# A change to a kernel

A Trainium2 kernel in raw Bass. Each change is traced through the code before it is run; then its result is given, and at the end why.

## The inputs

The reference program's inputs, by name, type and shape:

~~~text
L0_attn_hidden_states: float32 [4, 256, 512]
L0_attn_Wq: float32 [4096, 512]
L0_attn_Wk: float32 [1024, 512]
L0_attn_Wv: float32 [1024, 512]
L0_attn_Wo: float32 [512, 4096]
L0_attn_Wg: float32 [4096, 512]
L0_attn_Win: float32 [32, 512]
L0_attn_dt_bias: float32 [32]
L0_attn_A_log_bias: float32 [32]
L0_attn_gnorm_w: float32 [128]
L0_ffn_router_weight: float32 [64, 512]
L0_ffn_router_bias: float32 [64]
L0_ffn_expert_bias: float32 [64, 512]
L1_attn_in_proj_w: float32 [18560, 512]
L1_attn_conv_w: float32 [10240, 1, 4]
L1_attn_conv_b: float32 [10240]
L1_attn_dt_bias: float32 [128]
L1_attn_A_log: float32 [128]
L1_attn_D: float32 [128]
L1_attn_norm_w: float32 [8192]
L1_attn_out_proj_w: float32 [512, 8192]
L1_ffn_A: float32 [64, 16, 512]
L1_ffn_B: float32 [64, 512, 16]
L1_ffn_Wr: float32 [64, 512]
~~~

## The kernel

This version passes the check below. Parts that the changes do not touch are left out, as marked.

~~~python
from contextlib import ExitStack, contextmanager
import numpy as np
import concourse.bass as bass
from concourse import mybir
F32, F32R, BF16 = mybir.dt.float32, mybir.dt.float32r, mybir.dt.bfloat16
ALU = mybir.AluOpType
ACT = mybir.ActivationFunctionType
AX = mybir.AxisListType
ds = bass.ds
P = 128
NB, SEQ, HID = 4, 256, 512
TOK = NB * SEQ
NT = TOK // P
KC = HID // P
SLAB = 512
HALF = TOK // 2
EPS = 1e-5
HEAD = 32
H0, KV0, D0 = 32, 8, 128
REP0 = H0 // KV0
H1, P1, N1, G1 = 128, 64, 128, 8
INTER = H1 * P1
GH1 = H1 // G1
HH1 = GH1 // 2
NE = 64
# ... lines 26 to 43 left out
def joined(nc, K):
    with ExitStack() as K.mem:
        K.block = K.mem.enter_context(nc.Block())
        yield
class Core:
    pass
def build(nc, d, out):
    K = Core()
    with ExitStack() as ctx:
        K.sems = []
        def sem(name):
            s = ctx.enter_context(nc.semaphore(name))
            K.sems.append(s)
            return s
        def sb(name, shape, dt=F32):
            return ctx.enter_context(nc.sbuf_tensor(name, shape, dt))
        K.X = sb("X", [P, NT, HID])
        K.XTH = sb("XTH", [P, KC, TOK], F32R)
        K.XTL = sb("XTL", [P, KC, TOK], F32R)
        K.SH = [sb(f"slab_hi{i}", [P, KC, SLAB], F32R) for i in range(2)]
        K.SL = [sb(f"slab_lo{i}", [P, KC, SLAB], F32R) for i in range(2)]
        K.RAW = [sb(f"slab_raw{i}", [P, SLAB]) for i in range(KC)]
        K.ident = sb("ident", [P, P])
        K.st6 = sb("stats", [P, NT, 6])
        K.mv = sb("mean_var", [P, NT, 2])
        K.rstd = sb("rstd", [P, NT])
        K.mhalf = sb("minus_half", [P, NT])
        def bank(name):
            return ctx.enter_context(nc.psum_tensor(name, [P, SLAB], F32))
        K.PJ = [bank("proj0"), bank("proj1")]
        K.PT = bank("turned")
        K.PD = bank("decay")
        K.PY = bank("core_y")
        K.PO = bank("core_o")
        K.raw_loaded = [sem(f"raw_loaded{c}") for c in range(KC)]
        K.hi_done, K.lo_done = sem("hi_done"), sem("lo_done")
        K.unit_done = sem("unit_done")
        K.y_ready, K.turned = sem("y_ready"), sem("turned")
        K.ot_hi, K.ot_lo = sem("ot_hi"), sem("ot_lo")
        K.slab = K.unit = K.tile = 0
        S = {n: sem(n) for n in SEMS}
        K.S = S
# ... lines 86 to 106 stand in the diff
    + [f"{n}_{v}" for v in "01" for n in ("dt_ld", "dt_a", "dt_v", "dt_T", "dt_c", "dt_st")]
    + [f"{n}_{v}" for v in "01" for n in ("rt_ld", "rt_a", "rt_v", "rt_T", "rt_x", "rt_g")]
    + ["at_ld", "at_rows", "at_ra", "at_rope", "at_sum", "at_qh", "at_vT", "at_v", "at_vTT", "at_xc", "at_pair", "at_e", "at_m",
       "at_mask", "at_y", "at_th", "at_gate", "at_yg", "at_sq", "at_ss", "at_p", "at_x", "at_rl"]
    + ["bc_ld", "bc_w", "bc_a", "bc_tap", "bc_cm", "bc_st0", "bc_st1", "bc_st2", "bc_st3"]
    + ["mx_ld", "mx_bc", "mx_row0", "mx_row1", "mx_row2", "mx_row3", "mx_cut", "mx_a", "mx_tap", "mx_th", "mx_cm", "mx_hsT", "mx_pt", "mx_hs",
       "mx_pof", "mx_cb", "mx_bt", "mx_e", "mx_m", "mx_xc", "mx_hd", "mx_xd", "mx_y", "mx_yb",
       "mx_to", "mx_gth", "mx_gate", "mx_q", "mx_rs", "mx_acc0", "mx_acc1", "mx_x", "mx_p", "mx_sum", "mx_rl"]
    + ["ad_gate", "ad_st"]
)
def load_chunk(K, sp, n, c, src, width=SLAB):
    sp.wait_ge(K.lo_done, HEAD + KC * n + c - (KC - 1))
    sp.dma_start(K.RAW[c][:, 0:width], src).then_inc(K.raw_loaded[c], 16)
def split_hi(nc, K, act, n, par, c, last_unit, width=SLAB, scale=1.0):
# ... lines 121 to 127 left out
def split_lo(nc, K, dve, n, par, c, width=SLAB, scale=None):
# ... lines 129 to 135 left out
    op.then_inc(K.lo_done, 1)
def unit(nc, K, pe, par, parts, wait_slab=None, wait_tile=None):
    if wait_slab is not None:
        pe.wait_ge(K.lo_done, HEAD + KC * (wait_slab + 1))
    if wait_tile is not None:
        pe.wait_ge(K.ot_lo, HEAD + wait_tile + 1)
    to = K.PJ[par] if isinstance(par, int) else par
    for c in range(KC):
        ah, al, bh, bl = parts(c)
        nc.tensor.matmul(to[:, 0:bh.shape[-1]], al, bh, start=(c == 0), stop=False)
        nc.tensor.matmul(to[:, 0:bh.shape[-1]], ah, bl, start=False, stop=False)
        mm = nc.tensor.matmul(to[:, 0:bh.shape[-1]], ah, bh, start=False, stop=(c == KC - 1))
    mm.then_inc(K.unit_done, 1)
def channel_parts(K, slot, block, half):
    def parts(c):
        a, b = slice(block * P, block * P + P), slice(half * HALF, half * HALF + HALF)
        return K.SH[slot][:, c, a], K.SL[slot][:, c, a], K.XTH[:, c, b], K.XTL[:, c, b]
    return parts
# ... lines 154 to 162 left out
def turn_tile(nc, K, pe, m, src, free, count, bank=None):
# ... lines 164 to 169 left out
def tile_hi(nc, K, act, m, t, out_unit, bank=None):
# ... lines 171 to 174 left out
def tile_lo(nc, K, dve, m, t, bank=None):
# ... lines 176 to 180 left out
    S = K.S
# ... lines 182 to 217 left out
def norm_phase(nc, K, v, src, stats_made):
    S = K.S
    stats, aggr, rs, xn, xnT, xh, xl = (S[f"{n}_{v}"] for n in ("stats", "aggr", "rs", "xn", "xnT", "xh", "xl"))
    N, U = K.slab, K.unit
    mem = K.mem
# ... lines 223 to 225 left out
    block = K.block
# ... lines 227 to 314 left out
def decay_phase(nc, K, d, sums, dtk, turned):
    S = K.S
    ld, av, vv, tt, cc, st = (S[f"{n}_0"] for n in ("dt_ld", "dt_a", "dt_v", "dt_T", "dt_c", "dt_st"))
    N, U = K.slab, K.unit
    mem = K.mem
    def sb(name, shape, dt=F32):
        return mem.enter_context(nc.sbuf_tensor(f"{name}_0", shape, dt))
# ... lines 322 to 327 left out
    block = K.block
    @block.sync
    def _(sp):
# ... lines 331 to 334 left out
        for b in range(NB):
            sp.dma_start(sums[b].rearrange("c (h i) -> h c i", i=P),
                         G[b * H0:(b + 1) * H0, :].rearrange("h (c i) -> h c i", i=P)).then_inc(st, 16)
        sp.wait_ge(st, HEAD + 16 * NB)
    @block.tensor
    def _(pe):
        pe.wait_ge(S["xl_a"], HEAD + NT)
        for half in range(2):
            unit(nc, K, pe, half, channel_parts(K, N % 2, 0, half), wait_slab=N)
# ... lines 344 to 349 left out
    def _(act):
# ... lines 351 to 364 left out
        for k, (dst, bank, sign) in enumerate(((dtk, K.PT, 1.0), (turned[0], K.PD, 1.0), (turned[1], K.PO, -1.0))):
            act.wait_ge(tt, HEAD + k + 1)
            nc.scalar.activation(dst[:, :, :].rearrange("p (b i) h -> p i b h", i=2),
                                 bank[:, 0:2 * P].rearrange("p (i b h) -> p i b h", i=2, b=NB), ACT.Copy, scale=sign).then_inc(cc, 1)
# ... lines 369 to 401 left out
def attention_phase(nc, K, d, sums, dtk, upto, left):
    S = K.S
    N, U, T = K.slab, K.unit, K.tile
# ... lines 405 to 415 left out
    with ExitStack() as mem:
        def sb(name, shape, dt=F32):
            return mem.enter_context(nc.sbuf_tensor(f"at_{name}", shape, dt))
# ... lines 419 to 429 left out
        K.XTB = [PS[0], PS[1], PS[0], PS[1]]
# ... lines 431 to 434 left out
        GT = [sb(f"gate{i}", [P, SLAB]) for i in range(GRING)]
        SQ = [sb(f"sq{i}", [P, SLAB]) for i in range(2)]
        ss = [sb(f"ss{i}", [P, REP0]) for i in range(2)]
        rinv = [sb(f"rinv{i}", [P, REP0]) for i in range(2)]
        gnorm = sb("gnorm", [P, 1])
# ... lines 440 to 446 stand in the diff
            kind, i = units[s]
            return k[:, i * HALF:(i + 1) * HALF] if kind == "k" else q[:, i % 4, (i // 4) * HALF:(i // 4 + 1) * HALF]
        def load_slab(sp, n, kind, g, c):
            if kind == 0:
                load_chunk(K, sp, n, c, d["w_kv"][ds(g, 1), :, c, :].rearrange("g p n -> (g p) n"), 256)
            else:
                w = d[{1: "w_q", 2: "w_g", 3: "w_o"}[kind]]
                load_chunk(K, sp, n, c, w[ds(g, 1), :, c, :].rearrange("g p n -> (g p) n"))
        @block.sync
        def _(sp):
# ... lines 457 to 459 left out
            def round_(g, last):
# ... lines 461 to 466 left out
                for b in range(NB):
                    for it in range(2):
                        src = sums[b, it:it + 1, ds(REP0 * P * g, REP0 * P)].broadcast_to([P, REP0 * P])
                        sp.dma_start(GB[b][:, it, :, :].rearrange("p h n -> p (h n)"), src).then_inc(S["at_rows"], 16)
# ... lines 471 to 484 left out
        def _(pe):
# ... lines 486 to 494 left out
            def product(g, t):
# ... lines 496 to 508 left out
                mm.then_inc(S["at_y"], 1)
            def round_(g, last):
                n, m = N + 4 * g, T + NT * g
                for s, (kind, i) in enumerate(units):
                    if last:
                        for t in XT_AT.get(s, ()):
                            if t < 2:
                                pe.wait_ge(S["at_m"], HEAD + PAIRS * KV0)
# ... lines 517 to 544 left out
                    else:
                        pe.wait_ge(S["at_x"], HEAD + NT * g + pi + 1 - back)
                    slot, w = (N + slab_of[kind]) % 2, n + slab_of[kind]
                    if kind in "kv":
                        unit(nc, K, pe, s % 2, channel_parts(K, slot, int(kind == "v"), i), wait_slab=w)
                    elif kind == "q":
                        unit(nc, K, pe, s % 2, channel_parts(K, slot, i % 4, i // 4), wait_slab=w)
                    elif kind == "g":
                        unit(nc, K, pe, s % 2, token_parts(K, slot, i), wait_slab=w)
                    else:
                        unit(nc, K, pe, s % 2, output_parts(K, slot, i), wait_slab=w, wait_tile=m + i)
# ... lines 556 to 565 left out
        def _(act):
            act.wait_ge(S["at_ld"], HEAD + 48)
            def round_(g, last):
                n, u, m = N + 4 * g, U + SLOTS * g, T + NT * g
                for s, (kind, i) in enumerate(units):
# ... lines 571 to 582 left out
                    if r in YSLOT:
                        t = YSLOT.index(r)
                        act.wait_ge(S["at_y"], HEAD + NT * g + t + 1)
                        act.wait_ge(S["at_ss"], HEAD + NT * g + t - 1)
                        nc.scalar.activation(SQ[t % 2][:, :], K.PY[:, :], ACT.Square).then_inc(S["at_sq"], 1)
# ... lines 588 to 609 left out
                    if kind == "v":
                        act.wait_ge(K.unit_done, HEAD + u + s + 1)
                        act.wait_ge(S["at_vTT"], HEAD + 2 * g)
                        nc.scalar.activation(vT[:, i * HALF:(i + 1) * HALF], K.PJ[s % 2][:, :], ACT.Copy).then_inc(S["at_vT"], 1)
                    elif kind == "g":
                        act.wait_ge(K.unit_done, HEAD + u + s + 1)
                        act.wait_ge(K.turned, HEAD + m + before(i) + 1)
                        nc.scalar.activation(GT[i % GRING][:, :], K.PJ[s % 2][:, :], ACT.Tanh, scale=0.5).then_inc(S["at_th"], 1)
# ... lines 618 to 624 left out
        def _(dve):
            dve.wait_ge(S["at_ld"], HEAD + 48)
            def round_(g, last):
                n, u, m = N + 4 * g, U + SLOTS * g, T + NT * g
                for s, (kind, i) in enumerate(units):
# ... lines 630 to 671 left out
                    elif kind == "o":
                        dve.wait_ge(K.unit_done, HEAD + u + s + 1)
                        nc.vector.tensor_tensor(K.X[:, i, :], K.PJ[s % 2][:, :], K.X[:, i, :], ALU.add).then_inc(S["at_x"], 1)
                        if last:
                            dve.wait_ge(S["at_x"], HEAD + NT * g + i + 1)
                            stream_stats(nc, K, i, S["stats_b"])
                            tile_aggr(nc, K, dve, "b", i)
                    if last:
                        for t in XN_AT.get(s, ()):
                            if t == 0:
                                dve.wait_ge(S["at_rope"], HEAD + 10 * KV0)
# ... lines 683 to 688 left out
        def _(pool):
            def round_(g, last):
                m = T + NT * g
                for s, (kind, i) in enumerate(units):
# ... lines 693 to 715 left out
                    for t in range(NT):
                        if YSLOT[t] - 2 == r:
                            pool.wait_ge(S["at_v"], HEAD + 2 * g + t // 4 + 1)
                            pool.wait_ge(S["at_y"], HEAD + (NT * g + (t - 2 if t % 2 == 0 else t - 3)))
                            alone(pool)
                            nc.gpsimd.tensor_tensor(XC[t % 4][:, :, :], V[:, t:t + 1, :].broadcast_to([P, REP0, D0]),
                                                    bc(dtk[:, t, ds(REP0 * g, REP0)], [P, REP0, D0]), ALU.mult).then_inc(S["at_xc"], 1)
# ... lines 723 to 738 left out
def adapter_router(nc, K, d, block, mem, gates, room, XN, XTB, XT_PREV, room_read, room_reads):
    S = K.S
    av, vv, tt, xs = (S[f"{n}_1"] for n in ("rt_a", "rt_v", "rt_T", "rt_x"))
    N, U = K.slab, K.unit
    def sb(name, shape, dt=F32):
        return mem.enter_context(nc.sbuf_tensor(f"rt1_{name}", shape, dt))
# ... lines 745 to 753 left out
    def _(pe):
        for half in range(2):
            for t in (4 + 2 * half, 5 + 2 * half):
                tile_xt_turn(nc, K, pe, "d", t, XN[t % 4], XTB[t], XT_PREV[t])
            if half == 0:
                pe.wait_ge(S["mx_acc1"], HEAD + NT * G1 - 1)
                pe.wait_ge(S["xl_d"], HEAD + NT // 2)
            else:
                pe.wait_ge(S["mx_acc1"], HEAD + NT * G1)
                pe.wait_ge(S["xl_d"], HEAD + NT)
            unit(nc, K, pe, half, channel_parts(K, N % 2, 0, half), wait_slab=N)
# ... lines 765 to 770 left out
    def _(act):
        def scores(half):
            act.wait_ge(K.unit_done, HEAD + U + half + 1)
            nc.scalar.activation(scT[:, half * HALF:(half + 1) * HALF], K.PJ[half][:, :], ACT.Copy).then_inc(av, 1)
# ... lines 775 to 789 left out
    def _(dve):
# ... lines 791 to 825 left out
        step(nc.vector.tensor_tensor(gates, R1, bc(rs[:, :], [P, NT, NE]), ALU.mult))
    K.slab += 1
    K.unit += 2
def conv_start(nc, act, acc, bankp, cw3, cb, inc):
    nc.scalar.activation(acc[:, :], bankp[:, :], ACT.Identity, bias=cb, scale=cw3).then_inc(inc, 1)
def conv_taps(nc, dve, acc, bankp, taps, tap, count):
    a = acc[:, :].rearrange("p (b n) -> p b n", b=2)
    x = bankp[:, :].rearrange("p (b n) -> p b n", b=2)
    for k in range(1, 4):
        if k > 1:
# ... lines 836 to 841 stand in the diff
    DTS, BC = R + 1, R + 2
    u_dt = [U + 3, U + 8]
    mem = K.mem
    def u_bc(u):
        return U + 4 + u + (u >= 4)
    def sb(name, shape, dt=F32):
        return mem.enter_context(nc.sbuf_tensor(f"md_{name}", shape, dt))
    XNB, XNC = ([sb(f"xn{i}_{v}", [P, HID]) for i in range(4)] for v in "bc")
    ve = sb("var_eps", [P, NT])
    rbias, EB, scT = sb("router_bias", [P, 1]), sb("expert_bias", [P, HID]), sb("scores_T", [P, TOK])
    LG, E, R1, R2 = (sb(n, [P, NT, NE]) for n in ("scores", "exp", "rest", "rest2"))
# ... lines 853 to 859 left out
    acc = [sb(f"acc{i}", [P, HALF]) for i in range(4)]
    E0, E1 = (mem.enter_context(nc.psum_tensor(f"md_bank{i}", [P, SLAB], F32)) for i in range(2))
    block = K.block
    rld, rav, rvv, rtt, rxs, rgn = (S[f"{n}_0"] for n in ("rt_ld", "rt_a", "rt_v", "rt_T", "rt_x", "rt_g"))
    ld, av, vv, tt, cc, st = (S[f"{n}_1"] for n in ("dt_ld", "dt_a", "dt_v", "dt_T", "dt_c", "dt_st"))
    XTB = K.XTB[0:4] + [K.PY, K.PO, K.PD, K.PY]
    XTB_PREV = [0, 0, 0, 0, 4, 4, 4, 5]
    XTC = [E0, E1, K.PJ[0], K.PJ[1], K.PD, K.PT, K.PD, K.PT]
    XTC_PREV = [0, 0, 0, 0, 0, 0, 5, 6]
    SCB = [K.PT, E0]
    RTB = [E1, K.PJ[1]]
    MIX = [K.PY, K.PO, K.PD, K.PT]
    RING = [K.PJ[1], E0, E1, K.PY, K.PO, K.PJ[0]]
# ... lines 873 to 888 stand in the diff
        load(0)
        load(1)
        for u in range(32):
# ... lines 892 to 897 left out
            k = u // 8
            sp.dma_start(scratch[k * SLAB + (u % 4) * P:k * SLAB + (u % 4 + 1) * P, (u // 4 % 2) * HALF:(u // 4 % 2 + 1) * HALF],
                         acc[u % 4][:, :]).then_inc(S[f"bc_st{u % 4}"], 16)
# ... lines 901 to 906 stand in the diff
            tile_xt_turn(nc, K, pe, "b", t, XNB[t % 4], XTB[t], XTB_PREV[t])
        def turn_c(t):
            tile_xt_turn(nc, K, pe, "c", t, XNC[t % 4], XTC[t], XTC_PREV[t])
# ... lines 910 to 920 left out
        def mix(h):
            pe.wait_ge(rav, HEAD + (4, 12)[h])
            pe.wait_ge(rld, HEAD + 48)
            if h == 0:
                pe.wait_ge(S["xl_b"], HEAD + NT)
            for t in range(4 * h, 4 * h + 4):
                if h:
                    pe.wait_ge(rxs, HEAD + t - 3)
                rows = slice((t % 2) * NE, (t % 2 + 1) * NE)
                nc.tensor.matmul(MIX[t % 4][:, :], wT[rows, (t // 2) * P:(t // 2 + 1) * P], EB[rows, :],
                                 start=True, stop=True).then_inc(rtt, 1)
        def dt_unit(h):
# ... lines 933 to 935 left out
            unit(nc, K, pe, K.PJ[0], channel_parts(K, DTS % 2, 0, h), wait_slab=DTS)
        def turn(src, ready, bank, ats):
            pe.wait_ge(vv, HEAD + ready)
# ... lines 939 to 944 stand in the diff
        scores_turn(0)
        turn_b(6)
        turn_b(7)
        pe.wait_ge(S["xl_b"], HEAD + NT)
        unit(nc, K, pe, K.PJ[1], channel_parts(K, R % 2, 0, 1), wait_slab=R)
# ... lines 950 to 958 left out
        for u in range(32):
# ... lines 960 to 981 left out
            elif u >= 6:
                pe.wait_ge(S["bc_tap"], HEAD + 3 * (u - 5))
            unit(nc, K, pe, RING[u % 6], channel_parts(K, (BC + u // 8) % 2, u % 4, u // 4 % 2), wait_slab=BC + u // 8)
    @block.gpsimd
    def _(pool):
# ... lines 987 to 1017 left out
        def lows(n):
            for c in range(KC):
                pool.wait_ge(K.hi_done, HEAD + KC * n + c + 1)
                alone(pool)
                nc.gpsimd.tensor_tensor(K.SL[n % 2][:, c, :], K.RAW[c][:, :], K.SH[n % 2][:, c, :].bitcast(F32),
                                        ALU.subtract).then_inc(K.lo_done, 1)
# ... lines 1024 to 1044 left out
    def _(act):
# ... lines 1046 to 1049 left out
        def scores(h):
            act.wait_ge(K.unit_done, HEAD + U + h + 1)
            nc.scalar.activation(scT[:, h * HALF:(h + 1) * HALF], K.PJ[h][:, :], ACT.Identity, bias=rbias[:, :]).then_inc(rav, 1)
# ... lines 1053 to 1067 left out
        def z_half(h):
            act.wait_ge(K.unit_done, HEAD + u_dt[h])
            nc.scalar.activation(z[:, h * HALF:(h + 1) * HALF], K.PJ[0][:, :], ACT.Identity, bias=bias[:, :]).then_inc(av, 1)
# ... lines 1071 to 1074 left out
        act.wait_ge(rld, HEAD + 48)
# ... lines 1076 to 1095 left out
        for u in range(33):
# ... lines 1097 to 1106 left out
            if u < 32:
                act.wait_ge(K.unit_done, HEAD + u_bc(u))
                act.wait_ge(S[f"bc_st{u % 4}"], HEAD + 16 * (u // 4))
                blk = first_block + 4 * k + u % 4
                conv_start(nc, act, acc[u % 4], RING[u % 6], K.CW[:, blk:blk + 1, 3], K.CB[:, blk:blk + 1], S["bc_a"])
            if u > 0:
                act.wait_ge(S["bc_tap"], HEAD + 3 * u)
                nc.scalar.activation(acc[(u - 1) % 4][:, :], acc[(u - 1) % 4][:, :], ACT.Silu, scale=2.0).then_inc(S["bc_cm"], 1)
# ... lines 1115 to 1132 left out
            if u == R_AT:
                act.wait_ge(tt, HEAD + 5)
                nc.scalar.activation(to_end[:, :, :].rearrange("p b h -> p (b h)"), K.PT[:, :], ACT.Exp, scale=-1.0).then_inc(cc, 1)
                act.wait_ge(cc, HEAD + 4)
                nc.scalar.activation(from_start[:, :, :], upto[:, 1::2, :], ACT.Exp).then_inc(cc, 1)
    @block.vector
    def _(dve):
# ... lines 1140 to 1192 left out
        def taps(u):
            k = u // 8
            blk = first_block + 4 * k + u % 4
            dve.wait_ge(S["bc_a"], HEAD + u + 1)
            conv_taps(nc, dve, acc[u % 4], RING[u % 6], [K.CW[:, blk:blk + 1, i] for i in range(3)], S["bc_tap"], 3 * u)
# ... lines 1198 to 1220 left out
        nc.vector.tensor_scalar(K.CB[:, :], K.CB[:, :], 0.5, None, ALU.mult).then_inc(S["bc_w"], 1)
# ... lines 1222 to 1268 left out
def mixer_phase(nc, K, d, sums, scratch, dtk, upto, less, from_start, to_end, out):
    S = K.S
    N, U, T = K.slab, K.unit, K.tile
# ... lines 1272 to 1279 left out
    HW = HH1 * P1
    POOL_SILU = 6
    COLS = 4
    gain = 1.0 / (INTER // G1)
    XT_PREV = [0, 0, 0, 1, 2, 3, 4, 5]
    XN_AT = {OFF + 12: (0, 1), OFF + 13: (2, 3), OFF + 14: (4,), OFF + 15: (5,)}
    XT_AT = {OFF + 14: (0, 1), OFF + 15: (2, 3)}
# ... lines 1287 to 1299 stand in the diff
        CBM = sb("CBM", [P, NT, P])
        CBO = sb("CBO", [P, NB, P])
        acc = [sb(f"acc{i}", [P, HALF]) for i in range(3)]
        th = sb("th", [P, HALF])
        M = [sb(f"m{i}", [P, 4, P]) for i in range(4)]
        XCH = [sb(f"xch{i}", [P, HH1, P1]) for i in range(2)]
        XD = [sb(f"xd{i}", [P, HH1, P1]) for i in range(2)]
        TO = sb("to", [P, HW])
        HD = [sb(f"hd{i}", [P, HW]) for i in range(2)]
        acc.append(HD[1])
        TH = [th, TO]
# ... lines 1311 to 1323 stand in the diff
        def _(sp):
            def slab(q, j):
# ... lines 1326 to 1341 stand in the diff
                for s in range(2):
                    q = 2 * g + s
                    if s == 0:
                        sp.wait_ge(K.unit_done, HEAD + U + 2 * SLOTS * g)
                        sp.dma_start(BT[:, :], scratch[ds(g * P, P), :]).then_inc(S["mx_bc"], 16)
# ... lines 1347 to 1360 stand in the diff
            group(G1 - 1, True)
        @block.tensor
        def _(pe):
            def product(q, s, t):
# ... lines 1365 to 1368 left out
                if t == 0:
                    pe.wait_ge(S["mx_tap"], HEAD + 3 * NT * (q + 1))
                for h in range(HH1):
# ... lines 1372 to 1376 left out
                if t % 2:
                    pe.wait_ge(S["mx_xd"], HEAD + NB * q + b + 1)
                    pe.wait_ge(S["mx_to"], HEAD + NB * q + b)
                    nc.tensor.matmul(K.PO[:, :], CBO[:, b, :], XD[b % 2][:, :, :], start=True, stop=True).then_inc(S["mx_pof"], 1)
            def half(g, s, last):
                q = 2 * g + s
                n, m = N + 3 * q, T + NT * q
                for sl, (kind, i) in enumerate(units):
# ... lines 1385 to 1388 left out
                    if r in TURN:
                        t = TURN.index(r)
                        free, count = (K.ot_lo, m + t - 1) if t >= 2 else (S["mx_hs"], NT * q + 8)
                        if last and s == 1 and t == 7:
                            count = m + 7
# ... lines 1394 to 1399 stand in the diff
                        elif u >= 2:
                            pe.wait_ge(S["mx_hs"], HEAD + NT * q + u - 1)
                        for k in range(4):
                            tr = nc.tensor.transpose(TB[u % 2][:, k * P:(k + 1) * P], acc[u % 4][:, k * P:(k + 1) * P], K.ident[:, :])
                        tr.then_inc(S["mx_hsT"], 1)
                    if s == 0 and sl in (4, 6):
                        i4 = (sl - 4) // 2
                        pe.wait_ge(S["mx_bc"], HEAD + 32 * (g + 1))
                        if i4 == 0:
                            pe.wait_ge(S["mx_to"], HEAD + NB * q)
# ... lines 1410 to 1414 left out
                    if s == 0 and sl == 8:
                        pe.wait_ge(S["mx_cb"], HEAD + 2 * g + 2)
                        for b in range(NB):
                            mm = nc.tensor.matmul(K.PO[:, b * P:(b + 1) * P], BT[:, 2 * b * P:(2 * b + 1) * P],
                                                  CT[:, (2 * b + 1) * P:(2 * b + 2) * P], start=True, stop=True)
                        mm.then_inc(S["mx_a"], 1)
                    if r in YSLOT:
                        t = YSLOT.index(r)
# ... lines 1423 to 1428 stand in the diff
                    elif sl == 1:
                        pe.wait_ge(S["mx_m"], HEAD + 16 * q)
# ... lines 1431 to 1444 stand in the diff
                        unit(nc, K, pe, sl % 2, output_parts(K, slot, i), wait_slab=w, wait_tile=m + i)
            for g in range(G1):
                for s in range(2):
                    half(g, s, g == G1 - 1)
        def channel_scale(q, j, c):
# ... lines 1450 to 1455 stand in the diff
                n, u0, m = N + 3 * q, U + SLOTS * q, T + NT * q
                for sl, (kind, i) in enumerate(units):
                    r = sl - OFF
                    for j, c in split.get(sl, []):
                        w = channel_scale(q, j, c)
                        split_hi(nc, K, act, n + j, (N + s + j) % 2, c, u0 + ended[j], scale=1.0 if w is None else w,
                                 width=P if last and s == 1 and j == 3 else SLAB)
# ... lines 1463 to 1481 left out
                    if r in SCORE1:
# ... lines 1483 to 1485 left out
                        else:
                            act.wait_ge(S[f"mx_row{t % 4}"], HEAD + 32 * q + 32)
                        for k in range(2):
                            act.wait_ge(S["mx_m"], HEAD + 16 * q + 2 * t + k - 1)
                            if t == 0 and k == 1:
                                act.wait_ge(S["mx_tap"], HEAD + 3 * (NT * q + 5))
# ... lines 1492 to 1498 left out
                            if t >= 4:
                                rl.then_inc(S["mx_rl"], 1)
                                act.wait_ge(S["mx_rl"], HEAD + 8 * q + 2 * (t - 4) + k + 1)
                                ex = nc.scalar.activation(PD[k][:, :], PD[k][:, :], ACT.Exp, scale=-1.0)
                            ex.then_inc(S["mx_e"], 1)
# ... lines 1504 to 1506 left out
                    if kind == "x":
                        act.wait_ge(K.unit_done, HEAD + u0 + sl + 1)
                        act.wait_ge(S["mx_hsT"], HEAD + NT * q + max(sl - 3, 0))
                        if i == 3:
# ... lines 1511 to 1517 stand in the diff
                        nc.scalar.activation(GT[i % GRING][:, :], K.PJ[sl % 2][:, :], ACT.Tanh, scale=0.5).then_inc(S["mx_gth"], 1)
                    elif s == 0:
                        act.wait_ge(K.unit_done, HEAD + u0 + sl + 1)
                        act.wait_ge(S["mx_x"], HEAD + NT * g)
                        nc.scalar.activation(ACC[:, i, :], K.PJ[sl % 2][:, :], ACT.Copy).then_inc(S["mx_acc0"], 1)
                    if 1 <= sl < 9:
                        act.wait_ge(S["mx_tap"], HEAD + 3 * (NT * q + sl))
# ... lines 1525 to 1527 left out
                        if sl == 2:
                            act.wait_ge(S["mx_sum"], HEAD + NB * q)
                        nc.scalar.activation(TH[(sl - 1) % 2][:, :], acc[(sl - 1) % 4][:, :], ACT.Tanh).then_inc(S["mx_th"], 1)
            for g in range(G1):
                for s in range(2):
                    half(g, s, g == G1 - 1)
        @block.vector
        def _(dve):
            dve.wait_ge(S["mx_ld"], HEAD + 48)
            def half(g, s, last):
                q = 2 * g + s
                n, u0, m = N + 3 * q, U + SLOTS * q, T + NT * q
                for sl, (kind, i) in enumerate(units):
                    r = sl - OFF
                    for j, c in split.get(sl, []):
                        split_lo(nc, K, dve, n + j, (N + s + j) % 2, c, scale=channel_scale(q, j, c),
                                 width=P if last and s == 1 and j == 3 else SLAB)
# ... lines 1545 to 1547 left out
                    if s == 0 and sl in (4, 6):
                        i4 = (sl - 4) // 2
                        dve.wait_ge(S["mx_a"], HEAD + 3 * g + i4 + 1)
                        nc.vector.tensor_tensor(CBM[:, 4 * i4:4 * i4 + 4, :], K.PO[:, :].rearrange("p (t n) -> p t n", t=4),
                                                tri[:, :].unsqueeze(1).broadcast_to([P, 4, P]), ALU.mult).then_inc(S["mx_cb"], 1)
                    if r in YSLOT:
# ... lines 1554 to 1557 left out
                        nc.vector.tensor_tensor(HD[t % 2][:, :], K.PY[:, :], HD[t % 2][:, :], ALU.add).then_inc(S["mx_yb"], 1)
                        if t % 2:
                            dve.wait_ge(S["mx_pof"], HEAD + NB * q + b + 1)
# ... lines 1561 to 1563 left out
                            nc.vector.tensor_tensor(TO[:, :].rearrange("p (h n) -> p h n", h=HH1), K.PO[:, :].rearrange("p (h n) -> p h n", h=HH1),
                                                    bc(from_start[:, b, ds(HH1 * q, HH1)], [P, HH1, P1]), ALU.mult).then_inc(S["mx_to"], 1)
                    if r in SCORE1:
                        t = SCORE1.index(r)
                        for k in range(2):
                            dve.wait_ge(S["mx_e"], HEAD + 16 * q + 2 * t + k + 1)
                            dve.wait_ge(S["mx_y"], HEAD + NT * q + t - 1)
                            nc.vector.tensor_tensor(M[(2 * t + k) % 4][:, :, :], PD[k][:, :].rearrange("p (h n) -> p h n", h=4),
                                                    CBM[:, t:t + 1, :].broadcast_to([P, 4, P]), ALU.mult).then_inc(S["mx_m"], 1)
# ... lines 1573 to 1579 stand in the diff
                        a = acc[(sl - 1) % 4][:, :]
                        nc.vector.scalar_tensor_tensor(a, TH[(sl - 1) % 2][:, :], 1.0, a, ALU.add, ALU.mult).then_inc(S["mx_cm"], 1)
                    if last and s == 1:
                        for t in XT_AT.get(sl, ()):
                            tile_xt_lo(nc, K, dve, "d", t, XTB[t])
                    if kind == "g":
                        dve.wait_ge(S["mx_gth"], HEAD + NT * q + i + 1)
                        nc.vector.scalar_tensor_tensor(GT[i % GRING][:, :], GT[i % GRING][:, :], 1.0, K.PJ[sl % 2][:, :],
                                                       ALU.add, ALU.mult).then_inc(S["mx_gate"], 1)
                    elif kind == "o" and s == 1:
                        dve.wait_ge(K.unit_done, HEAD + u0 + sl + 1)
                        dve.wait_ge(S["mx_acc0"], HEAD + NT * g + i + 1)
                        nc.vector.tensor_tensor(ACC[:, i, :], K.PJ[sl % 2][:, :], ACC[:, i, :], ALU.add).then_inc(S["mx_acc1"], 1)
# ... lines 1593 to 1600 left out
                    if last and s == 1:
                        for t in XN_AT.get(sl, ()):
                            if t == 0:
                                dve.wait_ge(S["mx_bt"], HEAD + G1)
# ... lines 1605 to 1609 left out
        def _(pool):
            pool.wait_ge(S["mx_ld"], HEAD + 48)
            def half(g, s, last):
# ... lines 1613 to 1615 left out
                for sl in range(SLOTS):
                    r = sl - OFF
                    if sl == 0:
                        for t in range(4):
                            pool.wait_ge(S[f"mx_row{t}"], HEAD + 32 * q + 16)
# ... lines 1621 to 1623 left out
                    if 1 <= sl < 1 + POOL_SILU:
                        pool.wait_ge(S["mx_th"], HEAD + NT * q + sl)
                        alone(pool)
                        a = acc[(sl - 1) % 4][:, :]
# ... lines 1628 to 1632 left out
                    if last and s == 1 and sl == OFF + 12:
                        tiles_rstd(nc, K, pool, "d", 0, ve)
                    if r in SCORE1:
# ... lines 1636 to 1641 stand in the diff
                    if r in YSLOT:
                        t = YSLOT.index(r)
                        b = t // 2
                        pool.wait_ge(S["mx_yb"], HEAD + NT * q + t + 1)
                        if t % 2:
                            pool.wait_ge(S["mx_to"], HEAD + NB * q + b + 1)
                            alone(pool)
                            nc.gpsimd.tensor_tensor(HD[t % 2][:, :], HD[t % 2][:, :], TO[:, :], ALU.add).then_inc(S["mx_sum"], 1)
                            pool.wait_ge(S["mx_sum"], HEAD + NB * q + b + 1)
# ... lines 1651 to 1665 left out
                    if r in SCORE1:
# ... lines 1667 to 1669 left out
                        if t % 2 == 0:
                            pool.wait_ge(S["mx_xc"], HEAD + NT * q + t + 1)
                            pool.wait_ge(S["mx_pof"], HEAD + NB * q + b - 1)
# ... lines 1673 to 1697 left out
def adapter_phase(nc, K, d, gates, out, block, GT, first_banks):
    S = K.S
    N, U, T = K.slab, K.unit, K.tile
# ... lines 1701 to 1717 left out
    def _(pe):
        for h in range(2):
            n, m = N + 2 * h, T + NT * h
            order = ORDER_AD[h]
            for s, (kind, i) in enumerate(order):
# ... lines 1723 to 1725 left out
                if h == 0 and s == 0:
                    pe.wait_ge(S["mx_yb"], HEAD + 2 * NT * G1)
# ... lines 1728 to 1736 left out
                if kind == "g":
                    unit(nc, K, pe, bank(h, s), token_parts(K, N % 2, i), wait_slab=n)
                else:
                    unit(nc, K, pe, bank(h, s), output_parts(K, (N + 1) % 2, i), wait_slab=n + 1, wait_tile=m + i)
# ... lines 1741 to 1757 left out
    def _(dve):
        dve.wait_ge(S["mx_q"], HEAD + 2 * NT * G1)
# ... lines 1760 to 1786 left out
def layout(a):
# ... lines 1788 to 1794 left out
    return {
# ... lines 1796 to 1802 left out
        "w_dt0": np.tile(narrow(a["L0_attn_Win"]), (1, 1, P // H0)), "dt_bias0": np.tile(a["L0_attn_dt_bias"], P // H0).reshape(-1, 1),
# ... lines 1804 to 1817 left out
    sb = B.transpose(0, 2, 1).reshape(2, KC, P, HID).transpose(0, 2, 1, 3)
# ... lines 1819 to 1829 left out
~~~

## The check

Each version is built for the chip and then run in the instruction-level simulator with its race detector on. The run must end, and the outputs must be finite and agree with the reference within bounds. A version can fail by a data race, a semaphore race, a deadlock, NaN or inf, wrong values, a read of memory that it has not written, or a refusal by the build. The simulator fills memory that was never written with NaN and refuses most reads of bytes that still belong to an earlier tile.

## Change 1, to the kernel above

~~~diff
--- before.py
+++ after.py
@@ -86,21 +86,25 @@
         setup_phase(nc, K, d)
         sums = [nc.dram_tensor(f"sums{i}", s, F32, kind="Internal").ap() for i, s in enumerate(((NB, 2, H0 * P), (NT, P * P)))]
         bc_scratch = nc.dram_tensor("bc_scratch", (2 * G1 * N1, TOK), F32, kind="Internal").ap()
-        with ExitStack() as mem:
-            dt0, upto0, left0 = (mem.enter_context(nc.sbuf_tensor(n, [P, NT, H0], F32)) for n in ("dt0", "upto_sum0", "to_last0"))
-            with joined(nc, K):
-                norm_phase(nc, K, "a", d["w_dt0"], False)
-                decay_phase(nc, K, d, sums[0], dt0, [upto0, left0])
-            attention_phase(nc, K, d, sums[0], dt0, upto0, left0)
-        with ExitStack() as mem:
-            dt1, upto1, less1 = (mem.enter_context(nc.sbuf_tensor(n, [P, NT, P], F32)) for n in ("dt1", "upto_sum1", "less_sum1"))
-            from_start = mem.enter_context(nc.sbuf_tensor("from_start", [P, NB, P], F32))
-            to_end = mem.enter_context(nc.sbuf_tensor("to_end", [P, NB, P], F32))
-            K.CW = mem.enter_context(nc.sbuf_tensor("conv_w", [P, (INTER + 2 * G1 * N1) // P, 4], F32))
-            K.CB = mem.enter_context(nc.sbuf_tensor("conv_b", [P, (INTER + 2 * G1 * N1) // P], F32))
-            with joined(nc, K):
-                middle_phase(nc, K, d, sums[1], dt1, upto1, less1, from_start, to_end, bc_scratch)
-            mixer_phase(nc, K, d, sums[1], bc_scratch, dt1, upto1, less1, from_start, to_end, out)
+        with nc.Block() as K.block:
+            with ExitStack() as mem:
+                dt0, upto0, left0 = (mem.enter_context(nc.sbuf_tensor(n, [P, NT, H0], F32)) for n in ("dt0", "upto_sum0", "to_last0"))
+                with ExitStack() as K.mem:
+                    norm_phase(nc, K, "a", d["w_dt0"], False)
+                    decay_phase(nc, K, d, sums[0], dt0, [upto0, left0])
+                attention_phase(nc, K, d, sums[0], dt0, upto0, left0)
+            with ExitStack() as mem:
+                dt1, upto1, less1 = (mem.enter_context(nc.sbuf_tensor(n, [P, NT, P], F32)) for n in ("dt1", "upto_sum1", "less_sum1"))
+                from_start = mem.enter_context(nc.sbuf_tensor("from_start", [P, NB, P], F32))
+                to_end = mem.enter_context(nc.sbuf_tensor("to_end", [P, NB, P], F32))
+                K.CW = mem.enter_context(nc.sbuf_tensor("conv_w", [P, (INTER + 2 * G1 * N1) // P, 4], F32))
+                K.CB = mem.enter_context(nc.sbuf_tensor("conv_b", [P, (INTER + 2 * G1 * N1) // P], F32))
+                K.GB = [mem.enter_context(nc.sbuf_tensor(f"mx_g_all{i}", [P, HH1, P], F32)) for i in range(4)]
+                K.tri = mem.enter_context(nc.sbuf_tensor("mx_tri", [P, P], F32))
+                K.DB, K.NW = (mem.enter_context(nc.sbuf_tensor(f"mx_{n}", [P, w], F32)) for n, w in (("DB", H1), ("NW", INTER // P)))
+                with ExitStack() as K.mem:
+                    middle_phase(nc, K, d, sums[1], dt1, upto1, less1, from_start, to_end, bc_scratch)
+                mixer_phase(nc, K, d, sums[1], bc_scratch, dt1, upto1, less1, from_start, to_end, out)
 SEMS = (
     ["loaded", "loaded2"]
     + [f"{n}_{v}" for v in "abcd" for n in ("stats", "aggr", "rs", "xn", "xnT", "xh", "xl")]
@@ -440,7 +444,7 @@
         K.OTH = [sb(f"oth{i}", [P, KC, P], F32R) for i in range(2)]
         K.OTL = [sb(f"otl{i}", [P, KC, P], F32R) for i in range(2)]
         GB = [sb(f"g_all{b}", [P, 2, REP0, P]) for b in range(NB)]
-        block = mem.enter_context(nc.Block())
+        block = K.block
         def rotation(s):
             return s if s < 2 else s - 2
         def rotated(s, k, q):
@@ -836,6 +840,10 @@
             dve.wait_ge(tap, HEAD + count + k - 1)
         nc.vector.scalar_tensor_tensor(a[:, :, k:], x[:, :, 0:SEQ - k], taps[3 - k], a[:, :, k:],
                                        ALU.mult, ALU.add).then_inc(tap, 1)
+def row_load(K, sp, sums, q, t):
+    sp.wait_ge(K.S["mx_e"], HEAD + 16 * q + 2 * t - 6)
+    sp.dma_start(K.GB[t % 4][:, :, :].rearrange("p h n -> p (h n)"), sums[t:t + 1, ds(HH1 * P * q, HH1 * P)]
+                 .broadcast_to([P, HH1 * P])).then_inc(K.S[f"mx_row{t % 4}"], 16)
 def middle_phase(nc, K, d, sums, dtk, upto, less, from_start, to_end, scratch):
     S = K.S
     R, U = K.slab, K.unit
@@ -873,16 +881,19 @@
     STEPS = 9
     DT_READY, G_READY, R_READY = 8, 10, 11
     first_block = INTER // P
-    SCAN_AT, Q_AT, G_AT, R_AT, STORE_AT = 14, 18, 22, 26, 15
+    SCAN_AT, Q_AT, G_AT, R_AT, STORE_AT = 14, 18, 24, 28, 15
+    ROWS_AT = 24
     @block.sync
     def _(sp):
+        sp.wait_ge(S["at_y"], HEAD + NT * KV0)
         sp.dma_start(rbias[:, :], d["router_bias"]).then_inc(rld, 16)
-        for i in range(2):
-            sp.dma_start(EB[i * NE:(i + 1) * NE, :], d["expert_bias"]).then_inc(rld, 16)
         sp.dma_start(bias[:, :], d["dt_bias1"]).then_inc(ld, 16)
         sp.dma_start(alog[:, :], d["a_log1"]).then_inc(ld, 16)
         sp.dma_start(K.CW[:, :, :], d["conv_w"]).then_inc(S["bc_ld"], 16)
         sp.dma_start(K.CB[:, :], d["conv_b"]).then_inc(S["bc_ld"], 16)
+        sp.wait_ge(S["xnT_b"], HEAD + 4)
+        for i in range(2):
+            sp.dma_start(EB[i * NE:(i + 1) * NE, :], d["expert_bias"]).then_inc(rld, 16)
         def load(k):
             for c in range(KC):
                 load_chunk(K, sp, BC + k, c, d["w_bc"][k, :, c, :])
@@ -901,6 +912,13 @@
             if u == STORE_AT:
                 sp.wait_ge(vv, HEAD + G_READY)
                 sp.dma_start(sums.rearrange("t (h i) -> h t i", i=P), G[:, :].rearrange("h (t i) -> h t i", i=P)).then_inc(st, 16)
+            if u == ROWS_AT:
+                sp.dma_start(K.tri[:, :], d["tri"]).then_inc(S["mx_ld"], 16)
+                sp.dma_start(K.DB[:, :], d["D"]).then_inc(S["mx_ld"], 16)
+                sp.dma_start(K.NW[:, :], d["norm_w"]).then_inc(S["mx_ld"], 16)
+                sp.wait_ge(st, HEAD + 16)
+                for t in range(4):
+                    row_load(K, sp, sums, 0, t)
     @block.tensor
     def _(pe):
         def turn_b(t):
@@ -939,6 +957,8 @@
             for i, at in enumerate(ats):
                 tr = nc.tensor.transpose(bank[:, i * P:(i + 1) * P], src[:, at * P:(at + 1) * P], K.ident[:, :])
             tr.then_inc(tt, 1)
+        pe.wait_ge(S["at_x"], HEAD + NT * KV0 - 1)
+        pe.wait_ge(S["xl_b"], HEAD + 4)
         unit(nc, K, pe, K.PJ[0], channel_parts(K, R % 2, 0, 0), wait_slab=R)
         turn_b(4)
         turn_b(5)
@@ -1287,13 +1307,16 @@
     with ExitStack() as mem:
         def sb(name, shape, dt=F32):
             return mem.enter_context(nc.sbuf_tensor(f"mx_{name}", shape, dt))
+        PX = mem.enter_context(nc.psum_tensor("mx_normed", [P, SLAB], F32))
         PD = [K.PD, mem.enter_context(nc.psum_tensor("mx_decay1", [P, SLAB], F32))]
-        PX = mem.enter_context(nc.psum_tensor("mx_normed", [P, SLAB], F32))
         TB = [K.PT, PX]
         def turned_in(last, s, t):
             return K.PT if last and s == 1 and t == 7 else TB[t % 2]
         XTB = [PX, PD[0], PD[1], PX, PD[0], PD[1], PX, PD[0]]
-        XB = [K.PJ[0], PD[1], K.PJ[1], K.PY, PD[1], K.PJ[0], K.PJ[1], K.PY]
+        XB_FIRST = [PD[1], K.PJ[0], K.PJ[1], K.PY, PD[1], K.PJ[0], K.PJ[1], K.PY]
+        XB_LATER = [K.PJ[0], PD[1], K.PJ[1], K.PY, PD[1], K.PJ[0], K.PJ[1], K.PY]
+        def xb(q, i):
+            return (XB_LATER if q else XB_FIRST)[i]
         HS = sb("HS", [P, NT, HW])
         ACC = sb("ACC", [P, NT, HID])
         BT, CT = sb("BT", [P, TOK]), sb("CT", [P, TOK])
@@ -1311,13 +1334,11 @@
         GT = [sb(f"gate{i}", [P, SLAB]) for i in range(GRING)]
         K.OTH = [sb(f"oth{i}", [P, KC, P], F32R) for i in range(2)]
         K.OTL = [sb(f"otl{i}", [P, KC, P], F32R) for i in range(2)]
-        GB = [sb(f"g_all{i}", [P, HH1, P]) for i in range(4)]
-        tri = sb("tri", [P, P])
-        DB, NW = sb("DB", [P, H1]), sb("NW", [P, INTER // P])
+        GB, tri, DB, NW = K.GB, K.tri, K.DB, K.NW
         SSQ, ms, R1 = sb("ssq", [P, 2, NT]), sb("ms", [P, NT]), sb("r1", [P, NT])
         ve = sb("var_eps", [P, NT])
         XN = [x[:, i * SLAB:(i + 1) * SLAB] for x in (BT, CT) for i in range(2)]
-        block = mem.enter_context(nc.Block())
+        block = K.block
         def whole(ap):
             return ap.rearrange("g p n -> (g p) n")
         @block.sync
@@ -1326,16 +1347,6 @@
                 w = d[("w_x", "w_gate", "w_out")[j % 3]]
                 for c in range(KC):
                     load_chunk(K, sp, N + 3 * q + j, c, whole(w[ds(q + j // 3, 1), :, c, :]))
-            def row_load(q, t):
-                sp.wait_ge(S["mx_e"], HEAD + 16 * q + 2 * t - 6)
-                sp.dma_start(GB[t % 4][:, :, :].rearrange("p h n -> p (h n)"), sums[t:t + 1, ds(HH1 * P * q, HH1 * P)]
-                             .broadcast_to([P, HH1 * P])).then_inc(S[f"mx_row{t % 4}"], 16)
-            sp.dma_start(tri[:, :], d["tri"]).then_inc(S["mx_ld"], 16)
-            sp.dma_start(DB[:, :], d["D"]).then_inc(S["mx_ld"], 16)
-            sp.dma_start(NW[:, :], d["norm_w"]).then_inc(S["mx_ld"], 16)
-            sp.wait_ge(S["dt_st_1"], HEAD + 16)
-            for t in range(4):
-                row_load(0, t)
             for k in range(4):
                 sp.wait_ge(S[f"bc_st{k}"], HEAD + 16 * 8)
             def group(g, last):
@@ -1347,14 +1358,14 @@
                         sp.dma_start(CT[:, :], scratch[ds(g * P + G1 * N1, P), :]).then_inc(S["mx_bc"], 16)
                     slab(q, 2)
                     for t in range(4, NT):
-                        row_load(q, t)
+                        row_load(K, sp, sums, q, t)
                     if last and s == 1:
                         for c in range(KC):
                             load_chunk(K, sp, N + 3 * q + 3, c, d["w_r1"][:, c, :], P)
                     else:
                         slab(q, 3)
                         for t in range(4):
-                            row_load(q + 1, t)
+                            row_load(K, sp, sums, q + 1, t)
                         slab(q, 4)
             with sp.Fori(0, G1 - 1) as g:
                 group(g, False)
@@ -1394,6 +1405,8 @@
                         turn_tile(nc, K, pe, m + t, GT[t % GRING], free, count, turned_in(last, s, t))
                     if 4 <= sl < 12:
                         u = sl - 4
+                        if q == 0 and u == 0:
+                            pe.wait_ge(S["dt_c_1"], HEAD + 6)
                         pe.wait_ge(S["mx_cm"], HEAD + NT * q + u + 1)
                         if u == 0:
                             pe.wait_ge(K.ot_lo, HEAD + m)
@@ -1423,6 +1436,8 @@
                         if s == 0 and t == 0:
                             pe.wait_ge(S["mx_bt"], HEAD + g + 1)
                         product(q, s, t)
+                    if q == 0 and sl < 4:
+                        pe.wait_ge(S["bc_tap"], HEAD + 3 * (27, 30, 31, 32)[sl])
                     pk, pi = units[sl - 2]
                     if sl in (0, 2):
                         pe.wait_ge(S["mx_acc1" if s == 0 else "mx_acc0"], HEAD + (NT * g + (7 if sl == 0 else 8) - (NT if s == 0 else 0)))
@@ -1431,14 +1446,14 @@
                     elif sl == 3:
                         pe.wait_ge(S["mx_yb"], HEAD + NT * q)
                     elif sl < 10:
-                        pe.wait_ge(S["mx_tap"], HEAD + 3 * (NT * q + (1, 0, 2, 3, 5, 6)[sl - 4] + 1))
+                        pe.wait_ge(S["mx_tap"], HEAD + 3 * (NT * q + (int(q > 0), int(q == 0), 2, 3, 5, 6)[sl - 4] + 1))
                     elif pk == "g":
                         pe.wait_ge(S["mx_gate"], HEAD + NT * q + pi + 1)
                     else:
                         pe.wait_ge(S["mx_acc0" if s == 0 else "mx_acc1"], HEAD + NT * g + pi + 1)
                     slot, w = (N + s + slab_of[kind]) % 2, n + slab_of[kind]
                     if kind == "x":
-                        unit(nc, K, pe, XB[i], channel_parts(K, slot, i % 4, i // 4), wait_slab=w)
+                        unit(nc, K, pe, xb(q, i), channel_parts(K, slot, i % 4, i // 4), wait_slab=w)
                     elif kind == "g":
                         unit(nc, K, pe, sl % 2, token_parts(K, slot, i), wait_slab=w)
                     else:
@@ -1450,6 +1465,7 @@
             return NW[:, ds(4 * q + c, 1)] if j == 2 else None
         @block.scalar
         def _(act):
+            act.wait_ge(S["dt_st_1"], HEAD + 16)
             act.wait_ge(S["mx_ld"], HEAD + 48)
             def half(g, s, last):
                 q = 2 * g + s
@@ -1511,7 +1527,7 @@
                             act.wait_ge(K.y_ready, HEAD + m)
                         blk = 4 * q + i % 4
                         alone(act)
-                        conv_start(nc, act, acc[sl % 4], XB[i], K.CW[:, ds(blk, 1), 3], K.CB[:, ds(blk, 1)], S["mx_p"])
+                        conv_start(nc, act, acc[sl % 4], xb(q, i), K.CW[:, ds(blk, 1), 3], K.CB[:, ds(blk, 1)], S["mx_p"])
                     elif kind == "g":
                         act.wait_ge(K.unit_done, HEAD + u0 + sl + 1)
                         act.wait_ge(K.turned, HEAD + m + before(i) + 1)
@@ -1573,7 +1589,7 @@
                     if kind == "x":
                         dve.wait_ge(S["mx_p"], HEAD + NT * q + i + 1)
                         blk = 4 * q + i % 4
-                        conv_taps(nc, dve, acc[sl % 4], XB[i], [K.CW[:, ds(blk, 1), k] for k in range(3)], S["mx_tap"], 3 * (NT * q + i))
+                        conv_taps(nc, dve, acc[sl % 4], xb(q, i), [K.CW[:, ds(blk, 1), k] for k in range(3)], S["mx_tap"], 3 * (NT * q + i))
                     if 1 + POOL_SILU <= sl < 9:
                         dve.wait_ge(S["mx_th"], HEAD + NT * q + sl)
                         dve.wait_ge(S["mx_cm"], HEAD + NT * q + sl - 1)
@@ -1636,6 +1652,9 @@
                         t = SCORE1.index(r)
                         pool.wait_ge(S["mx_hs"], HEAD + NT * q + 4 * (t // 4 + 1))
                         pool.wait_ge(S["mx_y"], HEAD + NT * q + t - 1)
+                        if q == 0 and t == 0:
+                            for k in range(4):
+                                pool.wait_ge(S[f"bc_st{k}"], HEAD + 16 * 8)
                         alone(pool)
                         nc.gpsimd.tensor_tensor(XCH[t % 2][:, :, :], HS[:, t, :].rearrange("p (h n) -> p h n", h=HH1),
                                                 bc(dtk[:, t, heads], [P, HH1, P1]), ALU.mult).then_inc(S["mx_xc"], 1)
~~~

### Trace

1. Hunks in order.
 - build: one `nc.Block()` around everything, `joined` dropped. `K.GB`, `K.tri`, `K.DB` and `K.NW` move to the outer stack.
 - attention: its own block is gone.
 - `row_load` becomes a top-level function.
 - middle: `G_AT` 22→24, `R_AT` 26→28, `ROWS_AT` 24. sync gets waits on `at_y` and `xnT_b`, and the EB loads move later. tri/DB/NW and rows 0–3 load at u=24. tensor waits on `at_x` and `xl_b`.
 - mixer: PX and PD[1] swap allocation order. `XB` becomes `xb(q, i)`. New waits: `dt_c_1` 6 and `bc_tap` (tensor), `dt_st_1` (scalar), `bc_st` (gpsimd). The tap counts for sl 4 and 5 depend on q.

2. What the merge removes is the barrier at each phase end: decay→attention, attention→middle, middle→mixer. Each boundary now rests on semaphores and per-engine program order.

3. decay→attention: no wait is added, so is anything open? sync ends decay with `sp.wait_ge(st, HEAD + 16 * NB)`, so the row DMAs read `sums` after the stores landed and G has been read. scalar and vector open attention with `at_ld` HEAD+48, which only sync raises. tensor finished the decay transposes earlier in its own queue, and matmuls complete in program order per the Trainium skill (TensorE page). PJ[0] and PJ[1] were read by scalar before the values that those transposes take. The first vector write of k or q follows an attention unit, and so follows tensor's last decay read. dtk, written by scalar, reaches gpsimd through `at_vT`, the V transposes and `at_v`. The addresses of the three `at_ld` targets rest on lines left out. No printed line shows a conflict.

4. attention→middle, sync. `sp.wait_ge(S["at_y"], HEAD + NT * KV0)` is 64 products, all that attention issues, so it can be met. By then the score and product operands have been consumed. CW and CB sit after dt1, upto1, less1 (12288 B), from_start and to_end (4096 B), over early attention buffers. EB waits for `xnT_b` HEAD+4, the four turns done in attention (tiles 0–3; `turn_b(4)` comes later in the middle). tensor raises those before any middle instruction that needs EB, so there is no cycle. rbias is written without that wait and lies just below EB. Which attention buffer holds those bytes depends on lines left out.

5. attention→middle, tensor. `at_x` HEAD+63 covers output tile 6; the last attention output unit is tile 7. The first middle unit goes to PJ[0], half 0, needing tiles 0–3: `xl_b` HEAD+4. Provided tile 7 used PJ[1] by slot parity, PJ[0] is free. The second unit writes PJ[1] after `xl_b` HEAD+8, which needs the statistics of tile 7, taken after `at_x` 64. Closed.

6. Do the early row loads read sums[1] before it is stored? At u=15 sync issues the store, `st` += 16. At u=24 it waits `st` HEAD+16 before `row_load(K, sp, sums, 0, t)`. The full 16 means landed. Inside, `mx_e` is compared with 32+2t−6: 26, 28, 30, 32 for t=0..3, met from the start. K.GB is outside the middle's own stack, so no middle buffer shares it. `mx_ld` still gets 48, once only. The attention buffers under GB are long finished by u=24.

7. Later turns: `G_AT` and `R_AT` are names, and the printed scalar line `if u == R_AT` waits `tt` HEAD+5. The cc count: two banks each for dt and upto give 4, to_end gives 5, from_start 6. So tensor's `dt_c_1` HEAD+6 can be met and is the last increment, at u=28 of scalar's 33 trips. Scalar does not depend on mixer tensor work there.

8. PSUM into the mixer. E0 and E1 take the two banks after the six fixed ones. With PX allocated first, PX=E0 and PD[1]=E1. RING by u%6: u=26→E1, 27→PY, 28→PO, 29→PJ0, 30→PJ1, 31→E0. XB_FIRST: PD[1], PJ0, PJ1, PY with `bc_tap` 3×27, 3×30, 3×31, 3×32.
 - sl 0 writes E1: its last user u=26 is done at 27.
 - sl 1 writes PJ0: u=29, done at 30.
 - sl 2 writes PJ1: u=30, done at 31.
 - sl 3 writes PY: u=27, covered by 32.
 Taps follow conv_start through `bc_a`, so scalar's reads are covered too. TB[0]=PT waits for `dt_c_1`. TB[1]=PX=E0 (u=31) is covered by 32, as is PO at sl 4 (u=28).

9. Tap counts at sl 4 and 5. q=0: (0,1) → taps of x0 and x1; sl 4 writes PD[1] (x0's bank), sl 5 writes PJ0 (x1's bank). q=1: (1,0) → sl 4 writes PD[1] (x1's in XB_LATER), sl 5 PJ0 (x0's). sl 8 on PJ0 waits for x5, sl 9 on PJ1 for x6. scalar and vector both read `xb(q, i)`. tensor, scalar and vector (the printed loops) run `for g in range(G1)`, so q is an int.

10. SBUF into the mixer: can anything overwrite middle `acc` while its store DMA reads it? Offsets from the inner base: HS 0–16 KiB, ACC 16–32, BT 32–36, CT 36–40, CBM 40–44, CBO 44–46, acc 46–52, th 52–54, M 54–62, XCH 62–66, XD 66–70, TO 70–72, HD 72–76. Middle `acc` follows about 30 KiB of printed buffers plus those left out, plausibly about 56–68 KiB. XCH and XD are gpsimd's, behind the four `bc_st` HEAD+128 waits. M needs CBM, hence BT, which sync loads only after the same waits. BT and CT also have those waits ahead of them. scalar's early writes to acc and TO carry `dt_st_1`, which guards G. Whether TO or HD[1] touches middle `acc` needs the hidden lines; the estimate says no.

11. Space: base about 88.5 KiB, outer now about 35 KiB, middle about 70 KiB, roughly 194 KiB. The mixer total is unchanged, as its buffers only move outward.

12. Semaphores: no new sem is created and counters keep running. `mx_ld`, `mx_row*` and `dt_st_1` have one producer queue and count upward. Each new wait is met by earlier work on another engine, so no cycle appears.

13. Every boundary traced has a matching wait, and the PSUM table agrees slot by slot. The riskiest new access is the first mixer unit into PD[1]=E1, closed by `pe.wait_ge(S["bc_tap"], HEAD + 3 * (27, 30, 31, 32)[sl])`. What remains is an address overlap in lines left out, which would show as a race. The forecast is a pass.

Verdict before the run: it passes the check (chance of passing: 64 in 100).

### Result

The version failed with a semaphore race.

~~~text
SemaphoreRace: DVE (I-30111) increments semaphore 105:lo_done from 192 to 193 and is not ordered after PE (I-13077)'s wait for it >= 192, which can be met by Pool (I-11947) (incremented it to 190), Pool (I-11950) (incremented it to 191), Pool (I-11953) (incremented it to 192) and also by Pool (I-11947) (incremented it to 190), Pool (I-11950) (incremented it to 191) and this update: on hardware the wait may pass after either.
~~~

## Trying a fix

The message sets DVE's step of `lo_done` from 192 to 193 against PE's wait for 192, which Pool's steps to 190, 191 and 192 should meet. Counting one slab for decay, 32 for attention and six for the middle gives mixer `N` = 39, so 192 is HEAD + 4 * 40: slab `N`, the first `w_x`. Pool's `lows` likely finishes that slab in the middle. DVE then adds 193 with `split_lo` for slab 40. `load_chunk` for its chunk 0 waits only for 189, so nothing orders DVE after Pool's last three steps. The dropped block end did. While both count on `lo_done`, a repair must order DVE's first mixer step after Pool's 192. A wait at the head of the mixer's vector code covers every reader of 192, on sync and tensor alike; holding back on a single tensor wait would not.

~~~diff
--- before.py
+++ after.py
@@ -1551,4 +1551,5 @@
         def _(dve):
             dve.wait_ge(S["mx_ld"], HEAD + 48)
+            dve.wait_ge(K.lo_done, HEAD + KC * (N + 1))
             def half(g, s, last):
                 q = 2 * g + s
~~~

DVE's step to 193 now follows Pool's 190 to 192, so no wait for 192 or less can count it instead. Pool's steps belong to the middle and need no mixer work of DVE, so the wait can be met and adds no cycle. No buffer or count changes. The remaining risk is a second fault at the same boundary, such as mixer buffers over middle ones in lines left out, which this message stopped the run from reaching. Chance of passing: 64 in 100.

The patched version passed the check.

The run confirms that ordering DVE after Pool's last step clears the race, and the check found no second fault behind it; the patched version was not run on a chip. The patch cures the fault and keeps the whole change. It gives up only overlap of DVE's earliest mixer work with Pool's last lows; a wait just before the first `split_lo` would serve too. The text before the run was wrong to say that holding DVE back on a single tensor wait would not cover the readers on sync. If DVE's step were ordered after tensor's wait for 192, it would also be ordered after Pool's steps that met that wait, and so every reader of 192 would be covered. The slab count for decay rests on left-out lines, and so does the call of `lows` for slab `N`; that Pool made the steps to 190, 191 and 192 is shown by the message.

## Why change 1 failed

A wait for a count is safe from a later increment that could help to meet it without being counted by it only if that increment is ordered after the wait, or after the increments that the wait counted. The rule is what the message tests. Before the change the middle phase closed its own `nc.Block()` in `joined` before the mixer opened another, and that ordered the two producers of `lo_done`. By the code a chip is exposed too: PE could read a chunk of `K.SL` that Pool has not yet written (not run).

The trace in hindsight. Step 12 went wrong. It says "no new sem is created and counters keep running" and lists `mx_ld`, `mx_row*` and `dt_st_1` as having "one producer queue", but never asks the same of `lo_done`, the counter that carries every slab to `unit`. Step 2 had already said that each boundary rests on semaphores once the barriers go, yet steps 3 to 10 checked buffers and banks, not which engine raises a shared counter on each side. Printed lines showed both producers: `lows` on gpsimd and `split_lo` on vector.

Step 10 closed the overlap of `acc` with TO or HD[1] on an estimate ("the estimate says no"), and step 11's total used a guessed size for the middle phase. The patched version passed, but neither was shown by the trace. Step 9 counts vector among "the printed loops", but lines 1605 to 1609, where its loop would stand, are left out.

Step 13 repeated the error of step 12: "Every boundary traced has a matching wait" is false for `lo_done` at middle→mixer.

To carry over. When a change merges blocks and so removes the barrier between phases, list for each counter the engines that increment it on each side, and check that each increment by the new producer is ordered after every wait that it could help to meet without being counted by it, or after the old producer's increments that such a wait counts. Making the new producer's first increment wait for the old producer's last one is a simple way to get this.
